# Rescheduling of the context-statistics chain and the second FFN sign transposes across the Pool, Scalar, Tensor and Vector step functions

A Trainium2 kernel in raw Bass, reviewed for correctness before it was run.

## The reference

~~~python
import numpy as np
import jax
import jax.numpy as jnp
def _softmax(x, axis=-1):
    return jax.nn.softmax(x, axis=axis)
def _gelu(x):
    return jax.nn.gelu(x, approximate=True)
def _silu(x):
    return jax.nn.silu(x)
def _sigmoid(x):
    return jax.nn.sigmoid(x)
def _layernorm(x, axis=-1, eps=1e-05):
    m = jnp.mean(x, axis=axis, keepdims=True)
    v = jnp.var(x, axis=axis, keepdims=True)
    return (x - m) / jnp.sqrt(v + eps)
def _scatter_add(tgt, idx, src, axis=0):
    return tgt.at[idx].add(src)
def _segment_sum(src, seg, n):
    return jax.ops.segment_sum(src, seg, n)
kernel_name = 'mk_seq_preln_d1_jaxref_r4_ae2892'
def setup_inputs(seed: int=0):
    np.random.seed(seed)
    _w = jnp.asarray
    def _L0_attn_setup():
        import jax, jax.numpy as jnp
        import numpy as np
        import math
        LN_EPS = 1e-05
        def _layernorm(h, gamma, beta):
            mu = jnp.mean(h, axis=-1, keepdims=True)
            var = jnp.var(h, axis=-1, keepdims=True)
            return (h - mu) * jax.lax.rsqrt(var + LN_EPS) * gamma + beta
        key = jax.random.key(seed)
        ks = jax.random.split(key, 6)
        B, S, D = (4, 1024, 256)
        x = jax.random.normal(ks[0], (B, S, D), dtype=jnp.float32)
        W_omega = jax.random.normal(ks[1], (D, D), dtype=jnp.float32) / math.sqrt(D)
        b_omega = jnp.zeros((D,), dtype=jnp.float32)
        log_scale = jnp.full((D,), math.log(0.1), dtype=jnp.float32)
        ln_gamma = jnp.ones((4 * D,), dtype=jnp.float32)
        ln_beta = jnp.zeros((4 * D,), dtype=jnp.float32)
        W1 = jax.random.normal(ks[2], (2 * D, 4 * D), dtype=jnp.float32) / math.sqrt(4 * D)
        b1 = jnp.zeros((2 * D,), dtype=jnp.float32)
        W2 = jax.random.normal(ks[3], (D, 2 * D), dtype=jnp.float32) / math.sqrt(2 * D)
        b2 = jnp.zeros((D,), dtype=jnp.float32)
        return {'x': x, 'W_omega': W_omega, 'b_omega': b_omega, 'log_scale': log_scale, 'ln_gamma': ln_gamma, 'ln_beta': ln_beta, 'W1': W1, 'b1': b1, 'W2': W2, 'b2': b2}
    _L0_attn_in = _L0_attn_setup()
    def _L0_ffn_setup():
        import jax, jax.numpy as jnp
        import numpy as np
        EPS = 1e-05
        def _quantize(W):
            gamma = jnp.mean(jnp.abs(W))
            return jnp.clip(jnp.round(W / (gamma + EPS)), -1.0, 1.0)
        key = jax.random.key(seed)
        k_x, k_w1, k_b1, k_w2, k_b2 = jax.random.split(key, 5)
        n_embd = 256
        d_ff = 4 * n_embd
        B, S = (4, 1024)
        bound1 = 1.0 / np.sqrt(n_embd)
        bound2 = 1.0 / np.sqrt(d_ff)
        x = jax.random.normal(k_x, (B, S, n_embd), dtype=jnp.float32)
        W1 = jax.random.uniform(k_w1, (d_ff, n_embd), jnp.float32, -bound1, bound1)
        b1 = jax.random.uniform(k_b1, (d_ff,), jnp.float32, -bound1, bound1)
        W2 = jax.random.uniform(k_w2, (n_embd, d_ff), jnp.float32, -bound2, bound2)
        b2 = jax.random.uniform(k_b2, (n_embd,), jnp.float32, -bound2, bound2)
        return {'x': x, 'W1': W1, 'b1': b1, 'W2': W2, 'b2': b2}
    _L0_ffn_in = _L0_ffn_setup()
    _d = {'L0_attn_x': _L0_attn_in['x'], 'L0_attn_W_omega': _L0_attn_in['W_omega'], 'L0_attn_b_omega': _L0_attn_in['b_omega'], 'L0_attn_log_scale': _L0_attn_in['log_scale'], 'L0_attn_ln_gamma': _L0_attn_in['ln_gamma'], 'L0_attn_ln_beta': _L0_attn_in['ln_beta'], 'L0_attn_W1': _L0_attn_in['W1'], 'L0_attn_b1': _L0_attn_in['b1'], 'L0_attn_W2': _L0_attn_in['W2'], 'L0_attn_b2': _L0_attn_in['b2'], 'L0_ffn_W1': _L0_ffn_in['W1'], 'L0_ffn_b1': _L0_ffn_in['b1'], 'L0_ffn_W2': _L0_ffn_in['W2'], 'L0_ffn_b2': _L0_ffn_in['b2']}
    _x0 = _d['L0_attn_x']
    _d['L0_attn_x'] = jax.random.normal(jax.random.fold_in(jax.random.key(seed), 1), (16, 1024, 256), dtype=_x0.dtype)
    del _x0
    return _d
def reference(L0_attn_x, L0_attn_W_omega, L0_attn_b_omega, L0_attn_log_scale, L0_attn_ln_gamma, L0_attn_ln_beta, L0_attn_W1, L0_attn_b1, L0_attn_W2, L0_attn_b2, L0_ffn_W1, L0_ffn_b1, L0_ffn_W2, L0_ffn_b2):
    def _L0_attn_ref(x, W_omega, b_omega, log_scale, ln_gamma, ln_beta, W1, b1, W2, b2):
        import jax, jax.numpy as jnp
        import numpy as np
        import math
        LN_EPS = 1e-05
        def _layernorm(h, gamma, beta):
            mu = jnp.mean(h, axis=-1, keepdims=True)
            var = jnp.var(h, axis=-1, keepdims=True)
            return (h - mu) * jax.lax.rsqrt(var + LN_EPS) * gamma + beta
        B, S, D = x.shape
        omega = jnp.einsum('bsd,ed->bse', x, W_omega) + b_omega
        position = jnp.arange(1, S + 1, dtype=x.dtype).reshape(1, S, 1)
        pos_scale = 1.0 / jnp.sqrt(position)
        omega_scaled = omega * jnp.exp(log_scale) * pos_scale
        phi = jnp.cumsum(omega_scaled, axis=1)
        cos_phi = jnp.cos(phi)
        sin_phi = jnp.sin(phi)
        cm_real = x * cos_phi
        cm_imag = x * sin_phi
        mem_real = jnp.cumsum(cm_real, axis=1) / position
        mem_imag = jnp.cumsum(cm_imag, axis=1) / position
        ret_real = mem_real * cos_phi + mem_imag * sin_phi
        ret_imag = mem_imag * cos_phi - mem_real * sin_phi
        context = jnp.concatenate([cm_real, cm_imag, ret_real, ret_imag], axis=-1)
        h = _layernorm(context, ln_gamma, ln_beta)
        h = jnp.einsum('bsd,ed->bse', h, W1) + b1
        h = jax.nn.gelu(h, approximate=False)
        h = jnp.einsum('bsd,ed->bse', h, W2) + b2
        return x + h
    def _L0_ffn_ref(x, W1, b1, W2, b2):
        import jax, jax.numpy as jnp
        import numpy as np
        EPS = 1e-05
        def _quantize(W):
            gamma = jnp.mean(jnp.abs(W))
            return jnp.clip(jnp.round(W / (gamma + EPS)), -1.0, 1.0)
        Wq1 = _quantize(W1)
        Wq2 = _quantize(W2)
        h = jax.nn.relu(jnp.einsum('bsd,fd->bsf', x, Wq1) + b1)
        out = jnp.einsum('bsf,df->bsd', h, Wq2) + b2
        return out
    x = L0_attn_x
    x = x + _L0_attn_ref(_layernorm(x, axis=-1), L0_attn_W_omega, L0_attn_b_omega, L0_attn_log_scale, L0_attn_ln_gamma, L0_attn_ln_beta, L0_attn_W1, L0_attn_b1, L0_attn_W2, L0_attn_b2)
    x = x + _L0_ffn_ref(_layernorm(x, axis=-1), L0_ffn_W1, L0_ffn_b1, L0_ffn_W2, L0_ffn_b2)
    return x
_drawn_inputs = setup_inputs
def setup_inputs(seed=0):
    import zlib
    import numpy as np
    out = dict(_drawn_inputs(seed))
    spreads = {'L0_attn_b_omega': (0.0, 0.1),
     'L0_attn_log_scale': (-2.3025851249694824, 0.2),
     'L0_attn_ln_gamma': (1.0, 0.2),
     'L0_attn_ln_beta': (0.0, 0.1),
     'L0_attn_b1': (0.0, 0.1),
     'L0_attn_b2': (0.0, 0.1)}
    factors = {'L0_ffn_b1': 21.72, 'L0_ffn_b2': 64.0}
    for name, (base, spread) in spreads.items():
        noise = np.random.default_rng([zlib.crc32(name.encode()), seed]).standard_normal(out[name].shape)
        drawn = base * np.exp(spread * noise) if base else spread * noise
        out[name] = jnp.asarray(drawn.astype(out[name].dtype))
    for name, factor in factors.items():
        out[name] = (out[name] * factor).astype(out[name].dtype)
    return out
~~~

## The kernel before

This version passed the check below.

Parts that the change does not touch are left out, as marked.

~~~python
from contextlib import ExitStack
import concourse.bass as bass
from concourse import mybir
ALU = mybir.AluOpType
ACT = mybir.ActivationFunctionType
AX = mybir.AxisListType
F32 = mybir.dt.float32
F16 = mybir.dt.float16
BF16 = mybir.dt.bfloat16
U32 = mybir.dt.uint32
ABSMAX = bass.bass_isa.ReduceOp.absmax
P = 128
EPS = 1e-5
PI = 3.141592653589793
LN_SCALE = 512.0
SQUARE_SCALE = 1.0 / 64
RSTD_SCALE = 2.0 ** 14
ROUND = 12582912.0
TWO_PI = 6.283185
EXPONENT_BITS = 0x7F800000
def phase_mixer_layer(nc, x, w_omega, b_omega, log_scale, ln_gamma, ln_beta, w1, b1, w2, b2,
                      f_w1, f_b1, f_w2, f_b2, pos_table, out):
    BATCH, SEQ, D = x.shape
    E1, C = w1.shape
    F = f_w1.shape[0]
    CH = 512
    NT = CH // P
    CHUNKS = BATCH * SEQ // CH
    KD, KC, KE, KF = D // P, C // P, E1 // P, F // P
    PER_SEQ = SEQ // CH
    assert PER_SEQ == 2 and KD == 2 and C == 4 * D and KE == 4 and KF == 8
    SLOTS = 4
    LAG = 3
# ... lines 34 to 36 left out
    with ctx:
        def sb(name, shape, dt=F32):
            return ctx.enter_context(nc.sbuf_tensor(name, shape, dt))
        def sem(name):
            return ctx.enter_context(nc.semaphore(name))
# ... lines 42 to 137 left out
        KB = 256
# ... lines 139 to 162 left out
        ps = ctx.enter_context(nc.psum_tensor("ps", [P, 8, CH], F32))
# ... lines 164 to 285 left out
        def mixer_rows(c):
            if c.index == 0:
                return ps_rows_first
            return ps_rows_last if c.index == CHUNKS - 1 else ps_rows_b
        def need_turned1(eng, index):
            wait(eng, turned1_done, 16 * NT * (index - 1))
        def need_turned(eng, c, back=0):
            wait(eng, turned2_done, c.counts.value(16 * NT, 16 * NT * (c.more + 1 - back)))
# ... lines 294 to 310 left out
        FIRST_SIGNS = 1 + KC + KE // 2
# ... lines 312 to 318 left out
        SIGN_GROUPS = range(FIRST_SIGNS, len(groups))
        FW1_TURNED = FIRST_SIGNS + 2 * KD
        group_banks = [0] + [(1, 4, 5, 6, 0)[n % 5] for n in range(KC)] + [0, 1]
        group_banks += [n % 2 for n in range(len(SIGN_GROUPS))]
        def group_out(eng, n):
            if n == 0:
                eng.wait_ge(p_wo_lo, 1)
            elif n < FIRST_SIGNS:
                eng.wait_ge(p_lo, n)
            else:
                eng.wait_ge(p_plain, n - FIRST_SIGNS + 1)
        def first_chunks(eng):
# ... lines 331 to 338 left out
        def _(sp):
# ... lines 340 to 351 left out
            def step(s):
                if (c := s.chunk(0)) and c.index < CHUNKS - 1:
                    need(sp, h2_done, c)
                    need(sp, l2_done, c)
                    need_block(sp, f1_done, KF - 1, c, 1)
                    sp.sem_inc(turn2_begun, 1)
                    for j in range(NT):
                        sp.dma_start(turned2[:, :, :, j * P:(j + 1) * P].rearrange("p i k n -> p (i k) n"),
                                     rows2[:, j].rearrange("p i d -> p (i d)"), transpose=True).then_inc(turned2_done, 16)
                if (c := s.chunk(3)) and c.index >= 2:
                    need(sp, l1_done, c, 2)
                    need(sp, xf_done, c, 1)
# ... lines 364 to 368 left out
                if c := s.chunk(4):
                    need(sp, scaled_done, c, 2)
                    sp.dma_start(x_rows[:, c.b], x_v[c.index]).then_inc(x_loaded[c.b], 16)
                if (c := s.chunk(0)) and c.index < CHUNKS - 1:
                    need_dma(sp, x1_biased, c)
                    sp.dma_start(out_v[c.index], x1[:, c.b]).then_inc(stored[c.b], 16)
            run(sp, step, -2)
            last = Chunk(Counts(sp, CHUNKS - 2), 1)
            for half in range(2):
                need(sp, out_done, last, 0 if half == 0 else -1)
                sp.dma_start(out_v[last.index][:, 2 * half:2 * half + 2],
                             x1[:, last.b, 2 * half:2 * half + 2]).then_inc(stored[last.b], 16)
            sp.wait_ge(stored[0], 16 * (CHUNKS // 2))
# ... lines 382 to 385 left out
        def _(pool):
# ... lines 387 to 401 left out
                need(pool, rb_done, c)
                need(pool, qb_done, c)
                pool.dma_start(ri[:, :, :], qb[:, :, :], accum_op=ALU.add).then_inc(ri_done, 16)
            def base_bias(c):
                need(pool, scaled_done, c)
                pool.dma_start(base[:, c.b], b2_rows, accum_op=ALU.add).then_inc(base_biased[c.b], 16)
            def x1_bias(c):
                need(pool, xs2_done, c)
                pool.dma_start(x1[:, c.b], f_b2_rows, accum_op=ALU.add).then_inc(x1_biased[c.b], 16)
            def output_sum(c):
                need(pool, out_done, c)
                pool.dma_start(out_v[c.index], x1[:, c.b], accum_op=ALU.add).then_inc(added[c.b], 16)
            def inverse_std_2(c):
                need(pool, ve2_done, c)
                pool.tensor_tensor(rs2[:, :], ve2[:, :], minus_half[:, :], ALU.pow).then_inc(rs2_done, 1)
            def inverse_std_context(c):
                need(pool, cve_done, c)
                need(pool, spread_done, c, 1)
                pool.tensor_tensor(crs[:, :], cve[:, :], minus_half[:, :], ALU.pow).then_inc(crs_done, 1)
            def step(s):
                before, now, nxt, ahead, far = s.chunk(-1), s.chunk(0), s.chunk(1), s.chunk(2), s.chunk(3)
                if nxt and not now:
                    square_lo(nxt, ahead)
                if ahead:
                    base_bias(ahead)
                if now:
                    inverse_std_2(now)
                if nxt and now:
                    square_lo(nxt, ahead)
                if far:
                    inverse_std_1(far)
                if now:
                    x1_bias(now)
                if nxt:
                    inverse_std_context(nxt)
                if before:
                    output_sum(before)
                if ahead:
                    product_imag_sin(ahead)
                    retrieve(ahead)
                if ahead:
                    square_sums(ahead)
            def square_sums(c):
                need(pool, sqr_done, c)
                need(pool, sqi_done, c)
                pool.dma_start(sqr[:, :, :], turn[:, :, :], accum_op=ALU.add).then_inc(q2_done, 16)
                need_sum(pool, q2_done, c)
                need(pool, cl_done[3], c)
                pool.tensor_tensor(sqr[:, 0], sqr[:, 0], sqr[:, 1], ALU.add).then_inc(q_done, 1)
            def square_lo(c, after):
                if after:
                    need(pool, frac_done, after)
                need(pool, q_done, c)
                need(pool, qh_done, c)
                pool.tensor_tensor(q_lo, sqr[:, 0], q_hi, ALU.subtract).then_inc(ql_done, 1)
            def product_imag_sin(c):
                need(pool, mi_done, c)
                need(pool, sin_done, c)
                need(pool, sumr_done, c)
                need_sum(pool, rr_done, c, 1)
                pool.tensor_tensor(qa[:, :, :], mi[:, :, :], sn[:, :, :], ALU.mult).then_inc(qa_done, 1)
            first, second = first_chunks(pool)
            pool.wait_ge(p_om, 32)
            pool.tensor_tensor(exp_ls[:, :], e_base[:, :], lscale[:, :], ALU.pow).then_inc(p_exp, 1)
            inverse_std_1(first)
            pool.wait_ge(p_root, 1)
            pool.tensor_tensor(mags_all[:, 1:2], mags_all[:, 1:2], one_half[:, :], ALU.pow).then_inc(p_max, 1)
            inverse_std_1(second)
            retrieve(first)
            square_sums(first)
            pool.wait_ge(p_bias, 32)
            base_bias(first)
            prepared(pool)
            run(pool, step, -1)
        @block.scalar
        def _(act):
# ... lines 478 to 491 left out
            def normalise_1(c):
                need(act, t1_done, c, 1) if c.index < 3 else need(act, l1_done, c, 3)
                need(act, lean1_done, c)
                if c.index > 1:
                    need_sum(act, ri_done, c, 2)
                for j in range(NT):
# ... lines 498 to 500 left out
            def normalise_2(c):
                need(act, h2_done, c, 1)
                need(act, l2_done, c, 1)
                need_turned1(act, min(c.index + 2, CHUNKS - 1))
                need(act, lean2_done, c)
                for j in range(NT):
# ... lines 507 to 509 left out
            def whole_turns(c):
                need(act, y_done, c)
                need_sum(act, q2_done, c, 1)
                act.activation(turn[:, :, :], ph[:, :, :], ACT.Identity, bias=rounder[:, 0:1]).then_inc(turn_done, 1)
# ... lines 514 to 518 left out
            def sine(c):
                need(act, frac_done, c)
                need_sum(act, ri_done, c, 1)
                need(act, qa_done, c, 1)
                act.activation(sn[:, :, :], ph[:, :, :], ACT.Sin, scale=-TWO_PI).then_inc(sin_done, 1)
            def magnitude(c):
                need(act, frac_done, c)
                act.activation(turn[:, :, :], ph[:, :, :], ACT.Abs).then_inc(abs_done, 1)
            def cosine(c):
# ... lines 528 to 551 left out
            def square_imag(c):
                need(act, mi_done, c)
                need(act, cos_done, c)
                act.activation(turn[:, :, :], mi[:, :, :], ACT.Square, scale=SQUARE_SCALE).then_inc(sqi_done, 1)
            def spread_out(c):
                need(act, spread_done, c)
                need(act, z_done[KE - 1], c, 1)
# ... lines 559 to 583 left out
            def relu(c, m):
                need_block(act, f1_done, m, c)
                if m >= SLOTS:
                    need_block(act, rl_done, m - SLOTS, c)
                else:
                    need_block(act, rl_done, m + SLOTS, c, 1)
                act.activation(rf[:, m % SLOTS], ps[:, 4 + m % KE], ACT.Relu, scale=relu_scale[:, 0:1],
                               bias=relu_bias[:, m:m + 1]).then_inc(relu_done, 1)
            def relu_hi(c, m):
                need_block(act, relu_done, m, c)
                if m >= SLOTS:
                    need_block(act, f2_done, m - SLOTS, c)
                else:
                    need_block(act, f2_done, m + SLOTS, c, 1)
                act.copy(rh[:, m % SLOTS], rf[:, m % SLOTS]).then_inc(rh_done, 1)
            def last_mixer(before, now, last):
                sums_hi(last)
                output(before)
                normalise_2(now)
                second_hi(now)
                spread_out(last)
                for m in range(KE - 1):
                    gelu(last, m)
# ... lines 607 to 618 left out
            def step(s):
                before, now, nxt, ahead, far = s.chunk(-1), s.chunk(0), s.chunk(1), s.chunk(2), s.chunk(3)
                if now and not ahead:
                    if nxt:
                        last_mixer(before, now, nxt)
                    else:
                        output(before)
                        for m in range(KF):
                            relu(now, m)
                            relu_hi(now, m)
                    return
                if not now:
                    whole_turns(ahead)
                    prepared(act)
                if nxt:
                    sums_hi(nxt)
                if ahead:
                    base_scaled(ahead)
                if now and ahead:
                    whole_turns(ahead)
                if before:
                    output(before)
                if ahead:
                    sine(ahead)
                    magnitude(ahead)
                if now:
                    normalise_2(now)
                if ahead:
                    cosine(ahead)
                if nxt and not now:
                    for n in W2_GROUPS:
                        group_hi(n)
                    for n in W2_GROUPS:
                        group_lo(n)
                if now:
                    second_hi(now)
                if far:
                    normalise_1(far)
                if ahead:
                    modulated_hi(ahead)
                if far:
                    first_rows_hi(far)
                if nxt:
                    spread_out(nxt)
                    gelu(nxt, 0)
                    gelu(nxt, 1)
                    gelu(nxt, 2)
                    gelu_hi(nxt, 0)
                    gelu_hi(nxt, 1)
                if now:
                    relu(now, 0)
                    relu_hi(now, 0)
                if nxt:
                    gelu_hi(nxt, 2)
                if nxt and not now:
                    for n in SIGN_GROUPS[:4]:
                        group_hi(n)
                    gelu(nxt, 3)
                    gelu_hi(nxt, 3)
                    for n in SIGN_GROUPS[4:6]:
                        group_hi(n)
                if now:
                    relu(now, 1)
                    relu_hi(now, 1)
                    relu(now, 2)
                if ahead:
                    square_real(ahead)
                if now:
                    relu_hi(now, 2)
                    relu(now, 3)
                    relu_hi(now, 3)
                    relu(now, 4)
                if nxt and now:
                    gelu(nxt, 3)
                    gelu_hi(nxt, 3)
                if now:
                    relu(now, 5)
                    relu_hi(now, 4)
                if ahead:
                    square_imag(ahead)
                if now:
                    relu(now, 6)
                if ahead:
                    retrieved_real_hi(ahead)
                if now:
                    relu_hi(now, 5)
                    relu_hi(now, 6)
                if ahead:
                    retrieved_imag_hi(ahead)
                if now:
                    relu(now, 7)
                    relu_hi(now, 7)
                if nxt and not now:
                    for n in SIGN_GROUPS[6:]:
                        group_hi(n)
                if far:
                    act.activation(idle_sine[:, :], half_pi[:, 0:1], ACT.Sin)
            def group_hi(n):
                tiles, hi, lo, scale = groups[n]
                act.wait_ge(p_turned, n + 1)
                if lo is None:
                    act.copy(hi, ps[:, group_banks[n], :]).then_inc(p_plain, 1)
                else:
                    act.activation(hi, ps[:, group_banks[n], :], ACT.Copy,
                                   scale=up[:, scale:scale + 1]).then_inc(p_hi, 1)
            def group_lo(n):
                tiles, hi, lo, scale = groups[n]
                act.wait_ge(p_less, n)
                act.activation(lo, ps[:, group_banks[n], :], ACT.Copy,
                               scale=up[:, scale:scale + 1]).then_inc(p_lo, 1)
            def row_square(m):
                act.wait_ge(p_gamma, m + 1)
                if m >= 2:
                    act.wait_ge(p_squares, m - 1)
                act.activation(dump[:, (m % 2) * C:(m % 2 + 1) * C], w1_gamma[m], ACT.Square,
                               accum_out=row_squares[:, m:m + 1]).then_inc(p_squares, 1)
# ... lines 735 to 737 left out
            act.wait_ge(p_scales, 1)
            group_hi(0)
            first_turned(first)
            first_hi(first)
# ... lines 742 to 759 left out
            act.wait_ge(p_scales, 2)
            group_hi(1)
            sine(first)
            magnitude(first)
            cosine(first)
            normalise_1(second)
            for n in range(2, 6):
                group_hi(n)
            for n in range(1, 6):
                group_lo(n)
# ... lines 770 to 772 left out
            for n in range(6, 1 + KC):
                group_hi(n)
            for n in range(6, 1 + KC):
                group_lo(n)
# ... lines 777 to 784 left out
        def _(pe):
# ... lines 786 to 793 left out
            def omega(c):
                if c.index < 2:
                    need(pe, xh_done, c)
                    need(pe, xl_done, c)
                else:
                    need_turned1(pe, c.index)
                    need(pe, rbs_done, c, 2)
                    need(pe, csq_done, c, 2)
# ... lines 802 to 806 left out
                last.then_inc(omega_done, 1)
            def context_stats(c, after):
                for part in range(4):
                    need(pe, ch_done[part], c)
                    need(pe, cl_done[part], c)
                if after:
                    need(pe, u_done, after)
                for j in range(NT):
                    halves = [(a, k) for k in range(KC) for a in (ch, cl)]
# ... lines 816 to 824 left out
                last.then_inc(stats_done, 1)
            def spread(c):
                need(pe, crs_done, c)
                for j in range(NT):
                    last = pe.transpose(ps[:, 2, j * P:(j + 1) * P], crs[:, j:j + 1].to_broadcast([P, P]), ident[:, :])
                last.then_inc(spread_done, 1)
            def hidden(c, m):
                if c.index == 1:
                    need(pe, z_done[m], c, 1)
                    if m >= 2:
                        need(pe, x1_done, c, 1)
                elif m < 2:
                    need(pe, x1_done, c, 1)
                else:
                    need_block(pe, relu_done, KF - 4 + m, c, 2)
                if m == 0:
# ... lines 841 to 847 left out
                last.then_inc(w1_done[m], 1)
            def ffn_in(c, m, after):
                if m == 0 and c.index < CHUNKS - 1:
                    need_turned(pe, c)
                elif m == 0:
                    need(pe, h2_done, c)
                    need(pe, l2_done, c)
                if m == 0:
                    if isinstance(c.index, int) and c.index == 0:
                        pe.wait_ge(p_plain, len(SIGN_GROUPS))
                if m >= KE:
                    need_block(pe, relu_done, m - KE, c)
                elif after:
                    need(pe, z_done[m], after)
                else:
                    need_block(pe, relu_done, m + KE, c, 1)
                passes = [(a, k) for k in range(KD) for a in (h2, l2)]
# ... lines 865 to 868 left out
            def ffn_out(c, m):
# ... lines 870 to 873 left out
                for j in range(NT):
                    for a in (rh, rl):
                        last = pe.matmul(ps_rows_a[:, j], a[:, m % SLOTS, j * P:(j + 1) * P], fw2_t[:, m],
                                         start=(m == 0 and j % 2 == 0 and a is rh), stop=(m == KF - 1 and a is rl),
                                         skip_group_check=True)
                last.then_inc(f2_done, 1)
            def mixer_out(c, before):
                if before and c.index < CHUNKS - 1:
                    need_block(pe, relu_done, KE, before)
                    need_block(pe, relu_done, KE + 1, before)
                if not before:
                    pe.wait_ge(p_lo, W2_GROUPS[-1])
                for m in range(KE):
                    need(pe, gh_done[m], c)
                    need(pe, gl_done[m], c)
                if c.index == CHUNKS - 1:
                    need(pe, rbs_done, c)
                    need(pe, csq_done, c)
                rows = mixer_rows(c)
                for j in range(NT):
                    passes = [(a, w, m) for m in range(KE) for a, w in ((gh, w2_hi), (gh, w2_lo), (gl, w2_hi))]
                    for i, (a, w, m) in enumerate(passes):
                        last = pe.matmul(rows[:, j], a[:, m, j * P:(j + 1) * P], w[:, m],
                                         start=(i == 0), stop=(i == len(passes) - 1))
                last.then_inc(w2_done, 1)
            def last_transposes(c):
                need(pe, xs2_done, c)
                need(pe, x1_done, c)
                for k in range(KD):
                    for j in range(NT):
                        last = pe.transpose(ps[:, 2 + k, j * P:(j + 1) * P], xs2[:, j, k * P:(k + 1) * P], ident[:, :])
                last.then_inc(t1_done, 1)
            def step(s):
                now, nxt, ahead, far = s.chunk(0), s.chunk(1), s.chunk(2), s.chunk(3)
                if nxt:
                    hidden(nxt, 0)
                    if not now:
                        for n in W2_GROUPS:
                            turn_group(n)
                    hidden(nxt, 1)
                    context_stats(nxt, ahead)
                    if not now:
                        for n in W2_GROUPS:
                            less_hi(n)
                if nxt:
                    hidden(nxt, 2)
                    if not now:
                        for n in SIGN_GROUPS[:2]:
                            turn_signs(n)
                    spread(nxt)
                    hidden(nxt, 3)
                    if not now:
                        for n in SIGN_GROUPS[2:4]:
                            turn_signs(n)
                        omega(far)
                        for n in SIGN_GROUPS[4:6]:
                            turn_signs(n)
                        mixer_out(nxt, now)
                        for n in SIGN_GROUPS[6:]:
                            turn_signs(n)
                        return
                if now and not ahead:
                    for m in range(KF):
                        ffn_in(now, m, nxt)
                        if nxt and m == KE - 1:
                            mixer_out(nxt, now)
                        if m >= LAG:
                            ffn_out(now, m - LAG)
                    for m in range(KF - LAG, KF):
                        ffn_out(now, m)
                        if nxt and m == KF - 3:
                            last_transposes(nxt)
                    return
                for m in range(KF):
                    if now:
                        ffn_in(now, m, nxt)
                    if m == 5 and far:
                        omega(far)
                    if now and m >= LAG:
                        ffn_out(now, m - LAG)
                if nxt:
                    mixer_out(nxt, now)
                if now:
                    for m in range(KF - LAG, KF):
# ... lines 958 to 962 left out
            def turn_group(n):
# ... lines 964 to 966 left out
                elif scale == 1:
                    pe.wait_ge(p_fold, KE)
                else:
                    pe.wait_ge(p_w2, 16)
                bank_free(n)
                for q, (src, m, k) in enumerate(tiles):
                    to, tile = ps[:, group_banks[n], q * P:(q + 1) * P], src[:, m, k * P:(k + 1) * P]
                    if scale in (1, 2):
                        last = pe.matmul(to, tile, ident[:, :], start=(q == 0), stop=False, skip_group_check=True)
                    else:
                        last = pe.transpose(to, tile, ident[:, :])
                last.then_inc(p_turned, 1)
            def turn_signs(n):
                tiles = groups[n][0]
                pe.wait_ge(p_tern, 2 if n < FW1_TURNED else 4)
                bank_free(n)
                for q, (src, m, k) in enumerate(tiles):
# ... lines 984 to 1025 left out
        def _(dve):
# ... lines 1027 to 1078 left out
            def first_join(c):
# ... lines 1080 to 1082 left out
                dve.tensor_tensor(xf[:, :, :], xh, xl, ALU.add).then_inc(xf_done, 1)
            def phase_turns(c):
                need(dve, omega_done, c)
                need(dve, abs_done, c, 1)
# ... lines 1087 to 1092 left out
            def phase_sums(c):
# ... lines 1094 to 1096 left out
                for k in range(KD):
                    last = dve.tensor_tensor_scan(ph[:, k], ones[:, 0:1].to_broadcast([P, CH]), ph[:, k],
                                                  ph_carry[:, k] if c.b else 0.0, ALU.mult, ALU.add)
                last.then_inc(y_done, 1)
            def carry_phase(c):
                if not c.b:
                    need(dve, y_done, c)
                    dve.tensor_copy(ph_carry[:, :, :], ph[:, :, CH - 1:CH]).then_inc(ycarry_done, 2)
            def fraction(c):
# ... lines 1106 to 1108 left out
                dve.scalar_tensor_tensor(out=ph[:, :, :], in0=turn[:, :, :], scalar=ROUND, in1=ph[:, :, :],
                                         op0=ALU.subtract, op1=ALU.subtract).then_inc(frac_done, 1)
            def modulate_real(c):
                need(dve, xf_done, c)
# ... lines 1113 to 1141 left out
            def carry_real(c):
                if not c.b:
                    need(dve, sumr_done, c)
                    dve.tensor_copy(mr_carry[:, :, :], mr[:, :, CH - 1:CH]).then_inc(rcarry_done, 2)
            def memory_real(c):
                need(dve, sumr_done, c)
                if not c.b:
                    need(dve, rcarry_done, c, -1)
                table = pos_inv[:, c.b * CH:(c.b + 1) * CH].unsqueeze(1).to_broadcast([P, KD, CH])
                dve.tensor_tensor(mr[:, :, :], mr[:, :, :], table, ALU.mult).then_inc(mr_done, 1)
            def memory_imag(c):
                need(dve, sumi_done, c)
                if not c.b:
                    need(dve, icarry_done, c, -1)
                table = pos_inv[:, c.b * CH:(c.b + 1) * CH].unsqueeze(1).to_broadcast([P, KD, CH])
                dve.tensor_tensor(mi[:, :, :], mi[:, :, :], table, ALU.mult).then_inc(mi_done, 1)
            def product_real_sin(c):
                need(dve, mr_done, c)
                need(dve, sin_done, c)
                need_sum(dve, ri_done, c, 1)
                if c.index:
                    dve.wait_ge(l1_done, min(c.index, CHUNKS - 2))
                else:
                    dve.wait_ge(t1_done, 2)
                dve.scalar_tensor_tensor(out=qb[:, :, :], in0=mr[:, :, :], scalar=-1.0, in1=sn[:, :, :],
# ... lines 1167 to 1175 left out
            def context_lo(c, part, src):
                need(dve, ch_done[part], c)
                need(dve, w1_done[KE - 1], c, 2)
                dve.tensor_tensor(cl[:, c.b, 2 * part:2 * part + 2], src, ch[:, c.b, 2 * part:2 * part + 2],
                                  ALU.subtract).then_inc(cl_done[part], 1)
            def context_variance(c):
                need(dve, stats_done, c)
                dve.tensor_scalar(cmu[:, :], ps[:, 3, 0:NT], 1.0 / (RSTD_SCALE * C), None, ALU.mult).then_inc(cmu_done, 1)
# ... lines 1184 to 1194 left out
                dve.tensor_scalar(cve[:, :], cvar[:, :], 0.0, EPS * (LN_SCALE / RSTD_SCALE) ** 2, ALU.max, ALU.add)\
                   .then_inc(cve_done, 1)
            def scale_hidden(c, m):
                need(dve, w1_done[m], c)
                need(dve, rbs_done, c)
# ... lines 1200 to 1232 left out
            def relu_lo(c, m):
                need_block(dve, rh_done, m, c)
                if m >= SLOTS:
                    need_block(dve, f2_done, m - SLOTS, c)
                else:
                    need_block(dve, f2_done, m + SLOTS, c, 1)
                dve.tensor_tensor(rl[:, m % SLOTS], rf[:, m % SLOTS], rh[:, m % SLOTS], ALU.subtract)\
# ... lines 1240 to 1247 left out
            def last_mixer(now, last):
                lean_2(now)
                second_lo(now)
                context_variance(last)
                for m in range(KE):
                    scale_hidden(last, m)
                for m in range(KE):
                    gelu_lo(last, m)
# ... lines 1256 to 1265 left out
            def step(s):
                now, nxt, ahead, far = s.chunk(0), s.chunk(1), s.chunk(2), s.chunk(3)
                if now and not ahead:
                    if nxt:
                        last_mixer(now, nxt)
                    else:
                        for m in range(KF):
                            relu_lo(now, m)
                        output(now)
                    return
                if ahead:
                    fraction(ahead)
                if far:
                    statistics_1(far)
                if now:
                    lean_2(now)
                if nxt and not now:
                    dve.wait_ge(p_fw1, 16)
                    signs(0, fw1_in, fw1_signs)
                if ahead:
                    modulate_imag(ahead)
                    sums_imag(ahead)
                if far:
                    gains_1(far)
                if ahead:
                    modulate_real(ahead)
                    carry_imag(ahead)
                if nxt:
                    context_variance(nxt)
                if now:
                    second_lo(now)
                if ahead:
                    memory_imag(ahead)
                    sums_real(ahead)
                if far:
                    unit_squares(far)
                if ahead:
                    carry_real(ahead)
                if nxt:
                    scale_hidden(nxt, 0)
                    scale_hidden(nxt, 1)
                    scale_hidden(nxt, 2)
                if far:
                    first_rows_lo(far)
                if ahead:
                    memory_real(ahead)
                    retrieve_imag_cos(ahead)
                if nxt:
                    scale_hidden(nxt, 3)
                if now:
                    relu_lo(now, 0)
                if ahead:
                    retrieve_real_cos(ahead)
                if now:
                    relu_lo(now, 1)
                if ahead:
                    product_real_sin(ahead)
                if nxt and not now:
                    for m in range(KE):
                        gelu_lo(nxt, m)
                    dve.wait_ge(p_fw2, 16)
                    dve.wait_ge(p_tern, 2)
                    signs(1, fw2_in, fw2_signs)
                if ahead:
                    context_lo(ahead, 0, cmr[:, :, :])
                if nxt and now:
                    gelu_lo(nxt, 0)
                if now:
                    relu_lo(now, 2)
                if far:
                    first_join(far)
                if nxt and now:
                    gelu_lo(nxt, 1)
                if now:
                    relu_lo(now, 3)
                if nxt and now:
                    gelu_lo(nxt, 2)
                    gelu_lo(nxt, 3)
                if now:
                    relu_lo(now, 4)
                if ahead:
                    context_lo(ahead, 1, cmi[:, :, :])
                if far:
                    phase_turns(far)
                if ahead:
                    context_lo(ahead, 2, rr[:, :, :])
                if now:
                    relu_lo(now, 5)
                    relu_lo(now, 6)
                if ahead:
                    context_lo(ahead, 3, ri[:, :, :])
                if now:
                    relu_lo(now, 7)
                if nxt and not now:
                    dve.wait_ge(p_turned, FW1_TURNED)
                if nxt:
                    mixer_residual(nxt)
                if far:
                    phase_sums(far)
                    carry_phase(far)
                if nxt:
                    statistics_2(nxt)
                    spread_2(nxt)
            def powers(cols):
                link(dve.tensor_scalar(pw[:, cols], pw[:, cols], 1e-30, None, ALU.max))
                link(dve.tensor_scalar(pw[:, cols].bitcast(U32), pw[:, cols].bitcast(U32), EXPONENT_BITS, None,
                                       ALU.bitwise_and))
                link(dve.reciprocal(up[:, cols], pw[:, cols]))
                link(dve.tensor_scalar(up[:, cols], up[:, cols], 2.0 ** 14, None, ALU.mult))
                return dve.tensor_scalar(down[:, cols], pw[:, cols], 2.0 ** -14, None, ALU.mult)
            def signs(i, w, into):
                flat = w.rearrange("p m d -> p (m d)")
                over, under = (into[:, s].rearrange("p m d -> p (m d)") for s in range(2))
                dve.tensor_scalar(over, flat, thr[:, i:i + 1], None, ALU.is_gt).then_inc(p_tern, 1)
                dve.tensor_scalar(under, flat, neg_thr[:, i:i + 1], None, ALU.is_lt).then_inc(p_tern, 1)
            first, second = first_chunks(dve)
            dve.wait_ge(p_wo, 16)
            dve.wait_ge(p_exp, 1)
            for m in range(KD):
# ... lines 1385 to 1421 left out
            link(dve.tensor_scalar(pos_rsqrt[:, :], pos_rsqrt[:, :], down[:, 0:1], 1.0 / LN_SCALE, ALU.mult, ALU.mult))
            phase_turns(first)
            dve.wait_ge(p_spread, 2)
            dve.tensor_reduce(mags_all[:, 1:2], ps[:, 7, 0:P], AX.X, ALU.max).then_inc(p_root, 1)
# ... lines 1426 to 1464 left out
            context_lo(first, 3, ri[:, :, :])
            phase_turns(second)
            phase_sums(second)
            carry_phase(second)
# ... lines 1469 to 1485 left out
_INS = ['L0_attn_x', 'L0_attn_W_omega', 'L0_attn_b_omega', 'L0_attn_log_scale', 'L0_attn_ln_gamma',
        'L0_attn_ln_beta', 'L0_attn_W1', 'L0_attn_b1', 'L0_attn_W2', 'L0_attn_b2',
        'L0_ffn_W1', 'L0_ffn_b1', 'L0_ffn_W2', 'L0_ffn_b2']
def kernel(**inputs):
# ... lines 1490 to 1494 left out
    for name in _INS:
        a = np.ascontiguousarray(inputs[name])
        arrays[f"in_{name}"] = a
        args.append(nc.dram_tensor(f"in_{name}", a.shape, mybir.dt.from_np(a.dtype), kind="ExternalInput").ap())
# ... lines 1499 to 1502 left out
    args.append(nc.dram_tensor("in_positions", table.shape, F32, kind="ExternalInput").ap())
    args.append(nc.dram_tensor("out_0", shape, F32, kind="ExternalOutput").ap())
# ... lines 1505 to 1508 left out
~~~

## The change

The change shortens the path from the squared-context sums to the scaled hidden rows in the steady-state trips. `square_lo`, `context_stats`, `context_variance`, `inverse_std_context`, `spread`, `spread_out` and the first two `scale_hidden` calls all move earlier in the step. The second half of the sign-matrix transposes leaves the crowded prologue trip and goes into the gaps of trip 0, with `mixer_out` for chunk 0 ahead of `omega`. `square_lo` is now held by `y_done`, the phase scan, where it was held by `frac_done`.

~~~diff
--- before.py
+++ after.py
@@ -419,24 +419,24 @@
                 need(pool, spread_done, c, 1)
                 pool.tensor_tensor(crs[:, :], cve[:, :], minus_half[:, :], ALU.pow).then_inc(crs_done, 1)
             def step(s):
                 before, now, nxt, ahead, far = s.chunk(-1), s.chunk(0), s.chunk(1), s.chunk(2), s.chunk(3)
-                if nxt and not now:
-                    square_lo(nxt, ahead)
+                if nxt:
+                    square_lo(nxt, far if now else ahead)
                 if ahead:
                     base_bias(ahead)
                 if now:
                     inverse_std_2(now)
-                if nxt and now:
-                    square_lo(nxt, ahead)
+                if before:
+                    output_sum(before)
                 if far:
                     inverse_std_1(far)
+                if nxt and now:
+                    inverse_std_context(nxt)
                 if now:
                     x1_bias(now)
-                if nxt:
+                if nxt and not now:
                     inverse_std_context(nxt)
-                if before:
-                    output_sum(before)
                 if ahead:
                     product_imag_sin(ahead)
                     retrieve(ahead)
                 if ahead:
@@ -449,9 +449,9 @@
                 need(pool, cl_done[3], c)
                 pool.tensor_tensor(sqr[:, 0], sqr[:, 0], sqr[:, 1], ALU.add).then_inc(q_done, 1)
             def square_lo(c, after):
                 if after:
-                    need(pool, frac_done, after)
+                    need(pool, y_done, after)
                 need(pool, q_done, c)
                 need(pool, qh_done, c)
                 pool.tensor_tensor(q_lo, sqr[:, 0], q_hi, ALU.subtract).then_inc(ql_done, 1)
             def product_imag_sin(c):
@@ -640,27 +640,36 @@
                     output(before)
                 if ahead:
                     sine(ahead)
                     magnitude(ahead)
+                if now and now.index == 0:
+                    for n in SIGN_GROUPS[4:6]:
+                        group_hi(n)
                 if now:
                     normalise_2(now)
                 if ahead:
                     cosine(ahead)
+                if now and now.index == 0:
+                    for n in SIGN_GROUPS[6:]:
+                        group_hi(n)
                 if nxt and not now:
                     for n in W2_GROUPS:
                         group_hi(n)
                     for n in W2_GROUPS:
                         group_lo(n)
                 if now:
                     second_hi(now)
+                if nxt and now:
+                    spread_out(nxt)
                 if far:
                     normalise_1(far)
                 if ahead:
                     modulated_hi(ahead)
                 if far:
                     first_rows_hi(far)
+                if nxt and not now:
+                    spread_out(nxt)
                 if nxt:
-                    spread_out(nxt)
                     gelu(nxt, 0)
                     gelu(nxt, 1)
                     gelu(nxt, 2)
                     gelu_hi(nxt, 0)
@@ -674,10 +683,8 @@
                     for n in SIGN_GROUPS[:4]:
                         group_hi(n)
                     gelu(nxt, 3)
                     gelu_hi(nxt, 3)
-                    for n in SIGN_GROUPS[4:6]:
-                        group_hi(n)
                 if now:
                     relu(now, 1)
                     relu_hi(now, 1)
                     relu(now, 2)
@@ -707,11 +714,8 @@
                     retrieved_imag_hi(ahead)
                 if now:
                     relu(now, 7)
                     relu_hi(now, 7)
-                if nxt and not now:
-                    for n in SIGN_GROUPS[6:]:
-                        group_hi(n)
                 if far:
                     act.activation(idle_sine[:, :], half_pi[:, 0:1], ACT.Sin)
             def group_hi(n):
                 tiles, hi, lo, scale = groups[n]
@@ -909,29 +913,36 @@
                     hidden(nxt, 0)
                     if not now:
                         for n in W2_GROUPS:
                             turn_group(n)
+                    if now:
+                        context_stats(nxt, ahead)
+                    if now and now.index == 0:
+                        for n in SIGN_GROUPS[4:6]:
+                            turn_signs(n)
                     hidden(nxt, 1)
-                    context_stats(nxt, ahead)
+                    if now and now.index == 0:
+                        for n in SIGN_GROUPS[6:]:
+                            turn_signs(n)
+                    if now:
+                        spread(nxt)
+                    else:
+                        context_stats(nxt, ahead)
                     if not now:
                         for n in W2_GROUPS:
                             less_hi(n)
                 if nxt:
                     hidden(nxt, 2)
                     if not now:
                         for n in SIGN_GROUPS[:2]:
                             turn_signs(n)
-                    spread(nxt)
+                        spread(nxt)
                     hidden(nxt, 3)
                     if not now:
                         for n in SIGN_GROUPS[2:4]:
                             turn_signs(n)
+                        mixer_out(nxt, now)
                         omega(far)
-                        for n in SIGN_GROUPS[4:6]:
-                            turn_signs(n)
-                        mixer_out(nxt, now)
-                        for n in SIGN_GROUPS[6:]:
-                            turn_signs(n)
                         return
                 if now and not ahead:
                     for m in range(KF):
                         ffn_in(now, m, nxt)
@@ -1283,28 +1294,35 @@
                     dve.wait_ge(p_fw1, 16)
                     signs(0, fw1_in, fw1_signs)
                 if ahead:
                     modulate_imag(ahead)
+                if nxt and now:
+                    context_variance(nxt)
+                if ahead:
                     sums_imag(ahead)
                 if far:
                     gains_1(far)
                 if ahead:
                     modulate_real(ahead)
                     carry_imag(ahead)
-                if nxt:
+                if nxt and not now:
                     context_variance(nxt)
                 if now:
                     second_lo(now)
+                if nxt and now:
+                    scale_hidden(nxt, 0)
+                    scale_hidden(nxt, 1)
                 if ahead:
                     memory_imag(ahead)
                     sums_real(ahead)
                 if far:
                     unit_squares(far)
                 if ahead:
                     carry_real(ahead)
-                if nxt:
+                if nxt and not now:
                     scale_hidden(nxt, 0)
                     scale_hidden(nxt, 1)
+                if nxt:
                     scale_hidden(nxt, 2)
                 if far:
                     first_rows_lo(far)
                 if ahead:
@@ -1344,9 +1362,9 @@
                 if now:
                     relu_lo(now, 4)
                 if ahead:
                     context_lo(ahead, 1, cmi[:, :, :])
-                if far:
+                if far and now:
                     phase_turns(far)
                 if ahead:
                     context_lo(ahead, 2, rr[:, :, :])
                 if now:
@@ -1359,8 +1377,10 @@
                 if nxt and not now:
                     dve.wait_ge(p_turned, FW1_TURNED)
                 if nxt:
                     mixer_residual(nxt)
+                if far and not now:
+                    phase_turns(far)
                 if far:
                     phase_sums(far)
                     carry_phase(far)
                 if nxt:
~~~

## The check

The check is the build for the chip, then a run in the instruction-level simulator with its race detector on. The run must end, and the outputs must be finite and agree with the reference within bounds. The ways it can end:

A. it passes
B. a data race: two accesses to the same memory (SBUF, PSUM or DRAM) that nothing orders, a PSUM bank conflict among them
C. a semaphore race: a wait that different increments can meet, or an increment or clear that is not ordered with a wait and can change what the wait sees
D. deadlock or hang: instructions wait on each other for ever, whether the build finds the cycle, the simulator stops, or the run times out
E. NaN or inf turns up in an output or on the way
F. wrong values: finite, but they differ from the reference by more than the check allows
G. a read of memory that was never written or still holds another tile's data, or an access out of bounds
H. the build refuses the kernel: no space, an operand or instruction that the hardware rules do not allow, or a check of the builder such as low-precision accumulation
I. the chip stops the program with an error

## The review, before the run

Notation: step s has now=s, nxt=s+1, ahead=s+2, far=s+3, and `run(..., step, -1)` starts at s=-1. Every engine here issues its own stream in order.

**Pool `square_lo` (least trusted).** The call becomes `square_lo(nxt, far if now else ahead)`, and its wait becomes `need(pool, y_done, after)`. `y_done` rises by one per chunk, at `last.then_inc(y_done, 1)` in `phase_sums`.

- Step -1: `after` is chunk 1, so the wait is for 2. The Vector prologue has already run `phase_sums(second)`, so it is met.
- Step 0: `after` is chunk 3, so the wait is for 4. By the end of step -1 only chunks 0, 1 and 2 have been summed, so the count is 3. The fourth increment is `phase_sums(far)` at the tail of the Vector engine's own step 0.

Whether that tail can be reached while Pool waits:

- `phase_sums(3)` follows `phase_turns(3)`, which has `need(dve, omega_done, c)`.
- `omega(3)` sits on PE at `if m == 5 and far`, behind `spread(1)` of the same step.
- `spread(1)` has `need(pe, crs_done, c)`.
- `crs_done` for chunk 1 comes from Pool's `inverse_std_context(1)`, which stands after the blocked `square_lo(1, 3)` in Pool's order.

That closes a cycle using shown lines only.

A second path closes it too. Before its tail, the Vector engine must pass `scale_hidden(1, 0)`, which needs `rbs_done`. That comes from `spread_out(1)`, which needs `spread_done`. If the omitted part of `context_stats` waits on `ql_done`, as a sum of squares split into hi and lo would, the cycle is shorter still.

The old wait was `frac_done` of `ahead`, the Vector engine's first operation in the step, so it had no such loop. `y_done` of `ahead` would also be harmless, because it is produced at the end of the previous step. No other increment of `y_done` is shown. `whole_turns` uses `need(act, y_done, c)` with the same one-per-chunk meaning.

**Deferred sign groups.** These are groups 15 to 18, alternating banks 0 and 1. PE turns 15 and 16, then 17 and 18; ACT drains them in the same order, with `group_hi` waiting `p_turned` n+1. `bank_free` is not shown, but the order of turns and drains is unchanged. `ffn_in(0, 0)` still waits `p_plain` for 8, so bank reuse by `ffn_out` and the weight reads stay ordered. Apart from Pool, the chain `magnitude(2)`, `group_hi(15)`, `turn_signs(17)` is acyclic.

**Lifetime of `fw2_signs`.** It is now read one trip later. Its allocation is not shown, so an alias with a buffer written early in step 0 cannot be excluded. A buffer written only after `f1_done` of chunk 0 would be safe.

**PSUM banks of `omega`, statistics and spread.** `context_stats(nxt, ahead)` still waits `u_done` of `ahead`, and `spread` follows it on PE. `omega` still waits `rbs_done` and `csq_done` two chunks back. Safe.

**Prologue swap.** `mixer_out(0)` now precedes `omega(2)`. The Vector engine correspondingly runs `phase_turns(2)` after `mixer_residual(0)`, and the `gelu_lo` calls it depends on come earlier. No cycle.

**Vector and ACT moves.** `context_variance` and `scale_hidden` keep their own waits, and `spread_out` keeps `spread_done` and `z_done`. `output_sum(before)` depends on `out_done`, produced by ACT ahead of `sine`, so its earlier place is harmless.

**Shapes, dtypes, numerics.** No operand or arithmetic changes. All `y_done` increments come from one engine, so the new wait is not ambiguous; it is only too high.

The expected first failure is a stall in step 0: Pool held at `y_done` ≥ 4, with PE, ACT and Vector queued behind chunk 1's statistics.

Chances: A 4%, B 4%, C 1%, D 88%, E 0.5%, F 1%, G 0.5%, H 0.5%, I 0.5%.

Forecast: D

## The result

The version deadlocked.

~~~text
DeadlockException: Deadlock detected!
simulate(): machine quiescent with 24 timeline(s) still parked — deadlock:
  core 0 I-19221: parked on SemWait { wait: SyncWait { sync_type: semaphore, id: 233, ant_name: Some("rs2_done"), wait_mode: sem_ge_imm, wait_value: Some(1), wait_reg: None }, receive_overhead_ns: 7 }
  core 0 I-19224: parked on DeviceAcquire { device: Engine { engine: DVE, component: WAIT_STAGE }, role: OTHER, parts: DeviceParts { mask: 65535, mode: 0 } }
  core 0 I-1991: parked on SemWait { wait: SyncWait { sync_type: semaphore, id: 133, ant_name: Some("p_turned"), wait_mode: sem_ge_imm, wait_value: Some(16), wait_reg: None }, receive_overhead_ns: 8 }
  core 0 I-1993: parked on DeviceAcquire { device: Engine { engine: Activation, component: WAIT_STAGE }, role: OTHER, parts: DeviceParts { mask: 65535, mode: 0 } }
  core 0 I-1995: parked on DeviceAcquire { device: Engine { engine: Activation, component: WAIT_STAGE }, role: OTHER, parts: DeviceParts { mask: 65535, mode: 0 } }
  core 0 I-6684: parked on DeviceAcquire { device: Engine { engine: PE, component: WAIT_STAGE }, role: OTHER, parts: DeviceParts { mask: 65535, mode: 0 } }
  core 0 I-6684: parked on SemWait { wait: SyncWait { sync_type: semaphore, id: 198, ant_name: Some("ql_done"), wait_mode: sem_ge_imm, wait_value: Some(2), wait_reg: None }, receive_overhead_ns: 29 }
  core 0 I-6685: parked on DeviceAcquire { device: Engine { engine: PE, component: WAIT_STAGE }, role: OTHER, parts: DeviceParts { mask: 65535, mode: 0 } }
  core 0 I-6686: parked on DeviceAcquire { device: Engine { engine: PE, component: WAIT_STAGE }, role: OTHER, parts: DeviceParts { mask: 65535, mode: 0 } }
  core 0 I-6687: parked on DeviceAcquire { device: Engine { engine: PE, component: WAIT_STAGE }, role: OTHER, parts: DeviceParts { mask: 65535, mode: 0 } }
  core 0 I-6688: parked on DeviceAcquire { device: Engine { engine: PE, component: WAIT_STAGE }, role: OTHER, parts: DeviceParts { mask: 65535, mode: 0 } }
  core 0 I-6689: parked on DeviceAcquire { device: Engine { engine: PE, component: WAIT_STAGE }, role: OTHER, parts: DeviceParts { mask: 65535, mode: 0 } }
  core 0 I-6690: parked on DeviceAcquire { device: Engine { engine: PE, component: WAIT_STAGE }, role: OTHER, parts: DeviceParts { mask: 65535, mode: 0 } }
  core 0 I-6691: parked on DeviceAcquire { device: Engine { engine: PE, component: WAIT_STAGE }, role: OTHER, parts: DeviceParts { mask: 65535, mode: 0 } }
[cut]
~~~

## The repair

A later version passed the same check. Against the failing version:

~~~diff
--- before.py
+++ after.py
@@ -415,19 +415,19 @@
                 need(pool, ve2_done, c)
                 pool.tensor_tensor(rs2[:, :], ve2[:, :], minus_half[:, :], ALU.pow).then_inc(rs2_done, 1)
             def inverse_std_context(c):
                 need(pool, cve_done, c)
                 need(pool, spread_done, c, 1)
                 pool.tensor_tensor(crs[:, :], cve[:, :], minus_half[:, :], ALU.pow).then_inc(crs_done, 1)
             def step(s):
                 before, now, nxt, ahead, far = s.chunk(-1), s.chunk(0), s.chunk(1), s.chunk(2), s.chunk(3)
                 if nxt:
-                    square_lo(nxt, far if now else ahead)
+                    square_lo(nxt, ahead)
                 if ahead:
                     base_bias(ahead)
                 if now:
                     inverse_std_2(now)
                 if before:
                     output_sum(before)
                 if far:
                     inverse_std_1(far)
                 if nxt and now:
~~~

## Why

The cause is the pair of edits to `square_lo`: the call `square_lo(nxt, far if now else ahead)` and the wait `need(pool, y_done, after)`. The argument `far` is the fault.

**What the wait asks for.** In step 0, `nxt` is chunk 1 and `far` is chunk 3. With one increment per chunk, the wait is `y_done` >= 4. The body of `need` is left out, but the tool's targets fit this count. Only the Vector engine raises `y_done` in the printed lines, in `phase_sums`. By the end of step -1 it has summed chunks 0, 1 and 2, so the count is 3. The fourth comes from `phase_sums(far)`, near the end of its step 0.

**Places in code order, step 0.**
- Pool: `square_lo(1, 3)`, `base_bias(2)`, `inverse_std_2(0)`, and later `inverse_std_context(1)`.
- Vector: `fraction(2)`, `statistics_1(3)`, `lean_2(0)`, and much later `phase_turns(3)`, `phase_sums(3)`.
- PE: `hidden(1, 0)`, `context_stats(1, 2)`, `turn_signs(15)`.
- ACT: `sine(2)`, `magnitude(2)`, `group_hi(15)`.

**The cycle.** Pool stands at `square_lo(1, 3)`. It needs a `phase_sums(3)` that lies ahead of the Vector engine. The Vector engine is parked on `rs2_done` >= 1. The only printed increment of `rs2_done` is in `inverse_std_2`, which Pool reaches only after `square_lo`. Each waits for the other.

The code line that waits on `rs2_done` is left out, and the tool's line for that wait names no engine. I-19224, listed next, is held at the Vector engine's wait stage, and the PE and ACT waits shown are on other semaphores. ACT had passed `sine(2)`, which needs `frac_done` of chunk 2. The Vector engine was therefore past `fraction(2)` of step 0, so `lean_2(0)` is the likely place.

**The other parked engines follow.** PE waits for `ql_done` >= 2, the increment of `square_lo` for chunk 1, which fits `context_stats(1, 2)`. ACT waits for `p_turned` >= 16. `FIRST_SIGNS` is 1 + 8 + 2 = 11, so `SIGN_GROUPS[4:6]` is groups 15 and 16, and `group_hi(15)` waits for n + 1 = 16. PE would raise that in `turn_signs(15)`, behind its own parked instruction.

**Pool's own parked line is not in the printed output.** It is inferred. `ql_done` is below 2 and `rs2_done` is below 1, so Pool had not completed `square_lo` for chunk 1. Of the waits in that call, `q_done` comes from Pool's own earlier `square_sums`. `qh_done` probably comes from `sums_hi(1)`, which ACT had passed, though that body is left out. That leaves `y_done`.

**The repair** changes the one call back to `square_lo(nxt, ahead)`. In step 0 the wait becomes `y_done` >= 3, met by `phase_sums(2)` at the end of the Vector engine's step -1, which needs nothing from Pool's step 0. This cures the cycle. The repaired version passed with the race detector on, so the check found no ordering lost by it.

The printed repair leaves everything else alone: `square_lo` ahead of `inverse_std_2`, the use of `y_done` in place of `frac_done`, the early `context_stats`, `spread` and `spread_out`, and the sign groups deferred to trip 0. With the call changed back, these pass together. The order of `square_lo` and `inverse_std_2` only made the loop short. With the older order, the review's loop through `crs_done` would still close (not run).

Not settled: whether the `after` wait protects any memory, since the definition of `q_lo` is left out, and the exact line that waits on `rs2_done`.

## On a chip

The same wait would hang on a chip (not run): the Trainium skill's page "Debugging Trainium Hangs" gives an unsatisfiable set of semaphore waits as a cause of hangs, and its PSUM page says that the Scalar, Vector and GpSimd queues are strict FIFO, so Pool's `inverse_std_2` could not overtake the blocked `square_lo`. The run would end in a timeout, not in wrong data.

## The review in hindsight

The review was right, and the count decided it: "Step 0: `after` is chunk 3, so the wait is for 4", against three increments by the end of step -1. It then placed the fourth increment at the tail of the Vector engine's own step and asked what that tail needs from Pool.

Its loop through `omega(3)`, `spread(1)` and `crs_done` is a true cycle, but not the one that struck first. The Vector engine stopped much earlier, on `rs2_done` for chunk 0. The change had also moved `square_lo` ahead of `inverse_std_2(now)`, and the review did not list that move. Of what Pool still owes below the blocked call, it followed `inverse_std_context(1)` but not `inverse_std_2(0)`. Its closing picture, with the Vector engine queued "behind chunk 1's statistics", is therefore off. The printed code does not include the wait on `rs2_done`, but the new Pool order was visible in the diff.

It also said that "`y_done` of `ahead` would also be harmless", and that is exactly the repair that passed.

## What to carry to other kernels

When a wait in a software-pipelined step is pointed at a later chunk, compute its target and find the trip and the place in the producer's stream that meets it. If the producer does so late in the same trip, list everything the waiting engine still has to issue below the wait, and check whether the producer needs any of it first, directly or through another engine. If the target is met in the producer's previous trip, check in the same way what that trip needs from the waiting engine. When a call is moved up in an in-order stream, check each increment that it now stands in front of.
